# A change to a kernel

A Trainium2 kernel in raw Bass. Each change is traced through the code before it is run; then its result is given, and at the end why.

## The inputs

From the reference program:

~~~python
kernel_name = 'mk_gnn_preln_d1_gnn_r32_d9c630'
~~~

The reference program's inputs, by name, type and shape:

~~~text
x: float32 [500, 256]
src: int32 [16500]
dst: int32 [16500]
edge_attr_128: float32 [16500, 128]
edge_weight: float32 [16500]
L0_gnn_w1: float32 [256, 64]
L0_gnn_b1: float32 [64]
L0_gnn_kw1: float32 [128, 32]
L0_gnn_kb1: float32 [32]
L0_gnn_kw2: float32 [32, 4160]
L0_gnn_kb2: float32 [4160]
L0_gnn_w2: float32 [64, 256]
L0_gnn_b2: float32 [256]
L0_gnn_g_in: float32 [256]
L0_gnn_be_in: float32 [256]
L0_gnn_m_in: float32 [256]
L0_gnn_v_in: float32 [256]
L0_gnn_g_msg: float32 [64]
L0_gnn_be_msg: float32 [64]
L0_gnn_m_msg: float32 [64]
L0_gnn_v_msg: float32 [64]
L0_gnn_g_upd: float32 [64]
L0_gnn_be_upd: float32 [64]
L0_gnn_m_upd: float32 [64]
L0_gnn_v_upd: float32 [64]
L0_gnn_g_out: float32 [256]
L0_gnn_be_out: float32 [256]
L0_gnn_m_out: float32 [256]
L0_gnn_v_out: float32 [256]
~~~

## The kernel

This version passes the check below. Parts that the changes do not touch are left out, as marked.

~~~python
import concourse.bass as bass
from concourse import mybir
from contextlib import ExitStack
N, D, E, H, KH, DE = 500, 256, 16500, 64, 32, 128
P = 128
TILES = -(-E // P)
QT = 4
HT = QT // 2
GQ = 4
GT = QT * GQ
GROUPS = TILES // GT
assert TILES == GROUPS * GT + 1
FQUADS = GROUPS * GQ
QUADS = FQUADS + 1
PAIRS = 2 * FQUADS + 1
HALVES = 4
# ... lines 17 to 29 stand in the diff
    fp32, bf16, fp16, i32, u32 = (mybir.dt.float32, mybir.dt.bfloat16, mybir.dt.float16, mybir.dt.int32,
                                  mybir.dt.uint32)
    ALU = mybir.AluOpType
    ACT = mybir.ActivationFunctionType
    AX = mybir.AxisListType
    ds = bass.ds
    table = nc.dram_tensor("m_table", (2 * N, P), fp32).ap()
    with ExitStack() as ctx:
        def sb(name, shape, dt=fp32):
            return ctx.enter_context(nc.sbuf_tensor(name, shape, dt))
        def pb(name, shape, dt=fp32):
            return ctx.enter_context(nc.psum_tensor(name, shape, dt))
        def sem(name):
            return ctx.enter_context(nc.semaphore(name))
        xs = sb("xs", [NP, 2, 2, D])
        srcb = sb("srcb", [P, FQUADS * HT * P], fp16)
        srce = sb("srce", [P, TILES], i32)
        dste = sb("dste", [P, TILES], i32)
        tile_i = sb("tile_i", [P, TILES], i32)
        we = sb("we", [P, TILES])
        ea = sb("ea", [P, LEAD + 1, GT * P])
        ea_last = sb("ea_last", [P, P])
        w1s = sb("w1s", [P, 2, H])
        kw1s = sb("kw1s", [P, KH])
        kbd = sb("kbd", [P, CA, P])
        w2s = sb("w2s", [P, D])
# ... lines 56 to 62 stand in the diff
        sd = sb("sd", [P, 4])
        rs = sb("rs", [P, 4])
        nt = sb("nt", [P, 4])
        scl = sb("scl", [P, 4])
        bia = sb("bia", [P, 4])
        varo = sb("varo", [P, D])
        sdo = sb("sdo", [P, D])
        rso = sb("rso", [P, D])
        nto = sb("nto", [P, D])
        w2e = sb("w2e", [P, D])
        xb = sb("xb", [NP, 2, 2, D])
        st = sb("st", [NP, NC, 6])
        mv = sb("mv", [NP, NC, 2])
        lv = sb("lv", [NP, NC])
        lsd = sb("lsd", [NP, NC])
        lrs = sb("lrs", [NP, NC])
        lnt = sb("lnt", [NP, NC])
        lnb = sb("lnb", [NP, NC])
        h = sb("h", [NP, NC, D])
        lit = sb("lit", [P, 2, N])
        mt = sb("mt", [H, N])
        m3 = sb("m3", [NP, NC, 3, H], bf16)
        mrem = sb("mrem", [NP, NC, H])
        mrem2 = sb("mrem2", [NP, NC, H])
        mtab = sb("mtab", [NP, NC, 2, P])
        nid = sb("nid", [P, NC])
        par_i = sb("par_i", [P, TILES], i32)
        tpar_i = sb("tpar_i", [P, TILES], i32)
        par = sb("par", [P, TILES, 2])
        src2 = sb("src2", [P, TILES], i32)
        base = sb("base", [P, TILES])
        half_f = sb("half_f", [1, TILES + 3])
        half_i = sb("half_i", [1, TILES + 3], i32)
        rel = sb("rel", [P, TILES])
        off = sb("off", [P, TILES])
        off2 = sb("off2", [P, TILES])
# ... lines 99 to 129 stand in the diff
        h_ready = sem("h_ready")
        hT_ready = sem("hT_ready")
        li_ready = sem("li_ready")
        z_ready = sem("z_ready")
        mt_ready = sem("mt_ready")
        mT_ready = sem("mT_ready")
        m3_ready = sem("m3_ready")
        mtab_ready = sem("mtab_ready")
        table_sent = sem("table_sent")
        consts_ready = sem("consts_ready")
        bad_ready = sem("bad_ready")
        badsum_ready = sem("badsum_ready")
# ... lines 142 to 147 stand in the diff
        onehot_ready = sem("onehot_ready")
        front_done = sem("front_done")
        sm_ready = sem("sm_ready")
        rhs_ready = sem("rhs_ready")
        back_done = sem("back_done")
        prod_ready = sem("prod_ready")
        added = sem("added")
        sweep_done = sem("sweep_done")
        u_done = sem("u_done")
        updt_ready = sem("updt_ready")
        rows_ready = sem("rows_ready")
        w2e_ready = sem("w2e_ready")
        out_mm = sem("out_mm")
# ... lines 161 to 166 stand in the diff
            missed = eng.value_load(flag[0:1, 0:1], min_val=0, max_val=P)
            with eng.If(missed > 0):
                with eng.Fori(1, SWEEPS + 1) as s:
                    eng.wait_ge(sweep_done, s)
                    sweep(s)
                eng.wait_ge(sweep_done, SWEEPS + 1)
            eng.end_ifs()
# ... lines 174 to 200 stand in the diff
                sp.wait_ge(out_ready, 2 * c + 2)
                sp.dma_start(rows_of[:, c], outs[:, c]).then_inc(out_sent, 16)
# ... lines 203 to 232 stand in the diff
                            out=sg[:, slot, t, :], out_offset=None, in_=table,
                            in_offset=bass.IndirectOffsetOnAxis(ap=gfix[:, slot, t:t + 1].bitcast(u32), axis=0)
                        ).then_inc(gathered[slot], 16)
# ... lines 236 to 254 stand in the diff
                    gather(q)
                group(0, first=True)
                with pool.Fori(1, GROUPS - 1) as g:
                    group(g)
                group(GROUPS - 1, last=True)
# ... lines 260 to 272 stand in the diff
            act.wait_ge(scales_ready, 1)
            for c in range(NC):
                nc.scalar.activation(h[:, c, :], xs[:, c // 2, c % 2, :], ACT.Relu, scale=lrs[:, c:c + 1],
                                     bias=lnb[:, c:c + 1]).then_inc(h_ready, 1)
            act.wait_ge(scales_ready, 2)
            act.wait_ge(hT_ready, 1)
            for a in range(2):
                nc.scalar.activation(lit[:, a, :], pf[:, a, 0:N], ACT.Relu, scale=scl[:, a:a + 1],
                                     bias=bia[:, a:a + 1]).then_inc(li_ready, 1)
            act.wait_ge(z_ready, 1)
            nc.scalar.activation(mt[:], pa[0:H, 0, 0:N], ACT.Relu, scale=scl[0:H, 2:3],
                                 bias=bia[0:H, 2:3]).then_inc(mt_ready, 1)
# ... lines 285 to 294 stand in the diff
                        act.wait_ge(back_done, p0 + 2 * (qi - 1))
                    for t in range(HT):
                        for b in range(2):
                            ins = nc.scalar.activation(sm[:, pq, t, b, :], pf[:, pq, t * H:(t + 1) * H], ACT.Copy,
                                                       scale=par[:, ds(tile + t, 1), b])
                    ins.then_inc(sm_ready, 1)
                def take_products(qi, q, h, tiles=HT, first=False):
                    act.wait_ge(back_done, p0 + 2 * qi + (h + 1))
# ... lines 303 to 321 stand in the diff
            sweeps(act, sweep)
            act.wait_ge(u_done, 1)
            nc.scalar.activation(updt[:], pr[:, 0, 0:N // 2], ACT.Relu, scale=scl[:, 3:4],
                                 bias=bia[:, 3:4]).then_inc(updt_ready, 1)
        @block.vector
        def _(dve):
            done = [0]
            def step(ins):
                done[0] += 1
                ins.then_inc(dv, 1)
                dve.wait_ge(dv, done[0])
            def inverse_root(r, s, v, t):
                step(nc.vector.reciprocal(r, s))
                step(nc.vector.tensor_tensor(t, r, r, ALU.mult))
# ... lines 336 to 341 stand in the diff
            step(ins)
            for c in range(NC):
                ins = nc.vector.bn_aggr(mv[:, c, :], st[:, c, :])
            step(ins)
            step(nc.vector.tensor_scalar_add(lv[:], mv[:, :, 1], LN_EPS))
            dve.wait_ge(ld["cols"], 16)
            nc.vector.tensor_scalar_add(var[:], colp[:, 12:16], BN_EPS).then_inc(stats_ready, 1)
            dve.wait_ge(roots_ready, 1)
            dve.wait_ge(stats_ready, 1)
            inverse_root(lrs[:], lsd[:], lv[:], lnt[:])
            step(nc.vector.tensor_tensor(lnb[:], mv[:, :, 0], lrs[:], ALU.mult))
            nc.vector.tensor_scalar_mul(lnb[:], lnb[:], -1.0).then_inc(scales_ready, 1)
            inverse_root(rs[:], sd[:], var[:], nt[:])
            step(nc.vector.tensor_tensor(scl[:], colp[:, 0:4], rs[:], ALU.mult))
            step(nc.vector.tensor_copy(nt[:], colp[:, 8:12]))
            step(nc.vector.tensor_tensor(nt[:, 2:3], colp[:, 10:11], colp[:, 16:17], ALU.subtract))
            step(nc.vector.tensor_tensor(nt[:], nt[:], scl[:], ALU.mult))
            nc.vector.tensor_tensor(bia[:], colp[:, 4:8], nt[:], ALU.subtract).then_inc(scales_ready, 1)
# ... lines 360 to 370 stand in the diff
            step(nc.vector.tensor_copy(par[:, :, 1], par_i[:]))
            nc.vector.tensor_scalar(par[:, :, 0], par[:, :, 1], -1.0, 1.0, ALU.mult, ALU.add)
            nc.vector.tensor_scalar_mul(src2[:], srce[:], 2.0)
            step(nc.vector.tensor_single_scalar(tpar_i[:], tile_i[:], 1, op=ALU.bitwise_and))
            step(nc.vector.tensor_tensor(base[:], tile_i[:], tpar_i[:], ALU.subtract))
            step(nc.vector.tensor_scalar_mul(half_f[:, 0:TILES], base[0:1, :], 0.5))
            step(nc.vector.tensor_copy(half_i[:], half_f[:]))
            step(nc.vector.tensor_tensor(rel[:], dste[:], base[:], ALU.subtract))
            def slot_weights():
                for a in range(HALVES):
                    for b in range(2):
                        ins = nc.vector.scalar_tensor_tensor(out=wsel[:, :, b, a], in0=rel[:],
                                                             scalar=float(2 * a + b), in1=we[:],
                                                             op0=ALU.is_equal, op1=ALU.mult)
                return ins
            def half_weights():
                return nc.vector.tensor_tensor(wa[:], wsel[:, :, 0, :], wsel[:, :, 1, :], ALU.add)
            step(slot_weights())
            half_weights().then_inc(index_ready, 1)
            step(nc.vector.tensor_scalar_add(off[:], rel[:], -MID))
# ... lines 391 to 406 stand in the diff
            nc.vector.tensor_copy(mtab[:, :, 1, H:P], mp).then_inc(mtab_ready, 1)
            step(nc.vector.tensor_copy(m3[:, :, 0, :], mp))
            step(nc.vector.tensor_tensor(mrem[:], mp, m3[:, :, 0, :], ALU.subtract))
            step(nc.vector.tensor_copy(m3[:, :, 1, :], mrem[:]))
# ... lines 411 to 421 stand in the diff
            dve.wait_ge(cleared, 1)
            def sweep(s):
                f0, q0, p0, a0 = s * FQUADS, s * QUADS, s * PAIRS, s * TILES
                first_sweep = isinstance(s, int)
                def one_hot(qi, slot, chunks=range(NC), first=False):
                    if chunks[0] == 0 and not first:
                        dve.wait_ge(front_done, f0 + (qi - 3))
                    for c in chunks:
                        ins = nc.vector.tensor_scalar(oh[:, slot, c, :], srcb[0:NP, ds(qi * (HT * P), HT * P)],
                                                      nid[0:NP, c:c + 1], None, ALU.is_equal)
                    if chunks[-1] == NC - 1:
                        ins.then_inc(onehot_ready, 1)
                def outer(t0, qi, q, h, tiles=HT, first=False):
                    if h == 0:
                        dve.wait_ge(r_ready, q0 + (qi + 1))
                    if not first:
# ... lines 438 to 444 stand in the diff
                    dve.reg_load(regs[0:tiles], half_i[0:1, ds(t0, tiles)])
                    return [dve.snap(r, min_val=0, max_val=AW - HALVES) for r in regs[0:tiles]]
                def add(place, qi, q, t, first=False):
                    if t % HT == 0:
# ... lines 449 to 456 stand in the diff
                    for q in range(GQ):
                        qi, t0 = g * GQ + q, g * GT + q * QT
                        outers = 2 if not last or q < GQ - 2 else 1 if q == GQ - 2 else 0
                        one_hots = not last or q == 0
                        places = load_places(t0)
                        for t in range(QT):
                            add(places[t], qi, q, t, first and q == 0)
                            if t % HT == 0 and t // HT < outers:
                                outer(t0 + 2 * QT, qi + 2, q + 2, t // HT, HT if outers == 2 else 1)
# ... lines 466 to 472 stand in the diff
                    one_hot(q, q, first=True)
                for q in range(2):
                    for h in range(2):
# ... lines 476 to 482 stand in the diff
                    with dve.Fori(GROUPS - LEAD, GROUPS - 1) as g:
                        group(g)
                else:
                    with dve.Fori(1, GROUPS - 1) as g:
                        group(g)
                group(GROUPS - 1, last=True)
                add(load_places(TILES - 1, 1)[0], FQUADS, GQ, 0)
                dve.wait_ge(added, a0 + TILES)
            sweep(0)
            dve.sem_inc(sweep_done, 1)
            dve.wait_ge(flag_ready, 1)
            missed = dve.value_load(flag[0:1, 0:1], min_val=0, max_val=P)
            with dve.If(missed > 0):
                nc.vector.memset(am[:], 0.0)
                nc.vector.memset(base[:], float(-WIN))
                nc.vector.memset(half_f[:], float(-HALVES)).then_inc(win_step, 1)
                with dve.Fori(1, SWEEPS + 1) as s:
                    dve.wait_ge(sweep_done, s)
                    dve.wait_ge(win_step, s * 4 - 3)
                    nc.vector.tensor_scalar_add(half_f[:], half_f[:], float(HALVES))
                    nc.vector.tensor_scalar_add(base[:], base[:], float(WIN)).then_inc(win_step, 1)
# ... lines 504 to 512 left out
                    dve.sem_inc(sweep_done, 1)
            dve.end_ifs()
            dve.wait_ge(roots_ready, 2)
            inverse_root(rso[:], sdo[:], varo[:], nto[:])
            step(nc.vector.tensor_tensor(rso[:], rso[:], rowp[:, 0, :], ALU.mult))
            dve.wait_ge(ld["w2"], 32)
            nc.vector.tensor_tensor(w2e[:], w2s[:], rso[:], ALU.mult).then_inc(w2e_ready, 1)
            step(nc.vector.tensor_tensor(nto[:], rowp[:, 4, :], rowp[:, 2, :], ALU.subtract))
            step(nc.vector.tensor_tensor(nto[:], nto[:], rso[:], ALU.mult))
            step(nc.vector.tensor_tensor(nto[:], nto[:], rowp[:, 1, :], ALU.add))
            for c in range(NC):
                ins = nc.vector.tensor_tensor(xb[:, c // 2, c % 2, :], xs[:, c // 2, c % 2, :], nto[0:NP, :], ALU.add)
            step(ins)
            for c in range(NC):
                dve.wait_ge(out_mm, c + 1)
                nc.vector.tensor_tensor(outs[:, c // 2, c % 2, :], xb[:, c // 2, c % 2, :],
# ... lines 529 to 545 stand in the diff
                for a in range(2):
# ... lines 547 to 560 stand in the diff
                                          ident[0:H, 0:H])
            ins.then_inc(mT_ready, 1)
# ... lines 563 to 572 stand in the diff
                f0, q0, p0 = s * FQUADS, s * QUADS, s * PAIRS
                first_sweep = isinstance(s, int)
                def front(qi, slot, first=False):
                    pe.wait_ge(onehot_ready, f0 + (qi + 1))
                    if not first:
                        pe.wait_ge(sm_ready, f0 + (qi - 1))
                    pq = slot % 2
                    for t in range(HT):
                        for c in range(NC):
                            for part in range(3):
                                ins = nc.tensor.matmul(pf[:, pq, t * H:(t + 1) * H],
                                                       oh[:, slot, c, t * P:(t + 1) * P], m3[:, c, part, :],
                                                       start=c == 0 and part == 0, stop=c == NC - 1 and part == 2)
# ... lines 586 to 611 stand in the diff
                        if not (last and q == GQ - 1):
# ... lines 613 to 619 stand in the diff
                if first_sweep:
                    with pe.Fori(1, GROUPS - LEAD) as g:
                        group(g, edge=True)
                    with pe.Fori(GROUPS - LEAD, GROUPS - 1) as g:
                        group(g)
                else:
                    with pe.Fori(1, GROUPS - 1) as g:
                        group(g)
                group(GROUPS - 1, last=True)
# ... lines 629 to 638 stand in the diff
            pe.wait_ge(w2e_ready, 1)
            for c in range(2):
                for b in range(2):
                    nc.tensor.matmul(pa[0:NP, 2 * c + b, 0:D], updt[b * H:(b + 1) * H, c * NP:(c + 1) * NP],
                                     w2e[b * H:(b + 1) * H, :], start=True, stop=True).then_inc(out_mm, 1)
def kernel(x, src, dst, edge_attr_128, edge_weight, **params):
    import numpy as np
    import concourse.bacc as bacc
    from concourse import mybir as mb
    from concourse.bass_utils import run_bass_kernel_spmd
    p = {k[len("L0_gnn_"):]: np.asarray(v) for k, v in params.items()}
    src, dst, w = np.asarray(src), np.asarray(dst), np.asarray(edge_weight)
    pad = TILES * P - E
    src = np.concatenate([src, np.zeros(pad, src.dtype)])
    dst = np.concatenate([dst, np.repeat(dst[-1:], pad)])
    w = np.concatenate([w, np.zeros(pad, w.dtype)])
    kern = np.concatenate([p["kw2"], p["kb2"][None]]).reshape(C1, H + 1, H)
    wide = lambda v: np.concatenate([v, np.zeros(P - H, v.dtype)])
    twice = lambda v: np.concatenate([v, v])
    cols = [c for k in ("g", "be", "m", "v") for c in
            (p[k + "_in"][:P], p[k + "_in"][P:], wide(p[k + "_msg"]), twice(p[k + "_upd"]))] + [wide(p["b1"])]
    rows = [p[k + "_out"] for k in ("g", "be", "m", "v")] + [p["b2"], p["kb1"]]
    arrays = {
        "x": np.asarray(x),
        "src_row": src[:FQUADS * QT * P].reshape(FQUADS, 2, HT * P)[:, 1].reshape(1, -1),
        "src_col": src.reshape(TILES, P).T,
        "dst": dst.reshape(TILES, P).T,
        "tile_dst": dst[None, ::P],
        "w": w.reshape(TILES, P).T,
        "ea_t": np.concatenate([np.asarray(edge_attr_128), np.zeros((pad, DE), np.float32)]).T,
        "w1": p["w1"], "kw1": p["kw1"],
        "kmat": kern[:, 1:, :].transpose(2, 0, 1), "kmat0": kern[:, 0, :], "w2": p["w2"],
        "cols": np.stack(cols, axis=1), "rows": np.concatenate(rows)[None, :],
        "const": np.concatenate([np.eye(P), np.arange(P)[:, None]], axis=1).astype(np.float32),
# ... lines 673 to 676 left out
    args.append(nc.dram_tensor("out_x", (N, D), mb.dt.float32, kind="ExternalOutput").ap())
# ... lines 678 to 680 left out
~~~

## The check

Each version is built for the chip and then run in the instruction-level simulator with its race detector on. The run must end, and the outputs must be finite and agree with the reference within bounds. A version can fail by a data race, a semaphore race, a deadlock, NaN or inf, wrong values, a read of memory that it has not written, or a refusal by the build. The simulator fills memory that was never written with NaN and refuses most reads of bytes that still belong to an earlier tile. The race detector takes semaphore waits and drains, with what follows from them, as order. Queue order serves between TensorE's matmuls and transposes, except in the row-tile case below; on another engine it does not order a compute instruction's write after an earlier compute instruction's read, whatever the distance. It also counts as data races, when nothing orders them, two engines on one PSUM bank and 32-partition quadrant, reads included; two matmuls from different row tiles of one tiling mode into one bank and quadrant; and two Pool instructions in which different Q7 cores both read or both write the same 16 partitions, the cores being counted from each operand's start partition. A wait on an engine's compute instruction covers its earlier compute instructions. Most reads of SBUF or PSUM bytes last written under another tensor's name are refused, padding included.

## Change 1, to the kernel above

~~~diff
--- before.py
+++ after.py
@@ -17,13 +17,17 @@
 WIN = 2 * HALVES
 C1 = KH + 1
 RW = HALVES * C1
-TW = RW + 2 * HALVES
-CA = C1 + 2
+TW = RW + WIN
+ODD_B, MAIN, EVEN_B = 0, 2, C1 + 2
+CA = EVEN_B + 2
 AW = N // 2 + HALVES - 1
 NC, NP = 4, N // 4
 SWEEPS = -(-N // WIN)
-EARLY = 2
-LEAD = 3
+LEAD = 4
+BEFORE = LEAD + 1
+EDGE_STEPS = BEFORE + FQUADS - LEAD * GQ
+SRC_PARTS = (3 * GQ, 10, 10)
+assert sum(SRC_PARTS) == FQUADS
 BN_EPS = LN_EPS = 1e-5
 MID = (WIN - 1) / 2
 def gnn_kernel(nc, x, src_row, src_col, dst, tile_dst, w, ea_t, w1, kw1, kmat, kmat0, w2, cols, rows, const, out):
@@ -56,7 +60,6 @@
         colp = sb("colp", [P, 17])
         rowp = sb("rowp", [P, 5, D])
         kb1b = sb("kb1b", [P, KH])
-        kb1n = sb("kb1n", [P, KH])
         cst = sb("cst", [P, P + 1])
         ident, pcol = cst[:, 0:P], cst[:, P:P + 1]
         var = sb("var", [P, 4])
@@ -99,31 +102,34 @@
         worst = sb("worst", [P, 1])
         bad = sb("bad", [P, 1])
         ones = sb("ones", [P, 1])
+        root_of_one = sb("root_of_one", [P, 1])
         flag = sb("flag", [1, 1], i32)
         wsel = sb("wsel", [P, TILES, 2, HALVES])
         wa = sb("wa", [P, TILES, HALVES])
-        rsb = sb("rsb", [P, TILES, KH])
-        rq = sb("rq", [P, GQ, QT, C1])
+        rsb = sb("rsb", [P, TILES, C1])
+        rq = sb("rq", [P, GQ, QT, H])
         oh = sb("oh", [NP, GQ, NC, HT * P], bf16)
         sg = sb("sg", [P, GQ, HT, P])
         sm = sb("sm", [P, 2, HT, 2, H])
         gfix = sb("gfix", [P, GQ, HT], i32)
         rhs = sb("rhs", [P, 2, QT, C1, HALVES])
-        prod = sb("prod", [P, GQ, HT, TW])
+        prod = sb("prod", [P, GQ, HT * TW])
         am = sb("am", [P, CA, AW])
-        updt = sb("updt", [P, N // 2])
-        outs = sb("outs", [NP, 2, 2, D])
+        updt = lit[:, 0, 0:N // 2]
+        outs = h[:].rearrange("p (c b) d -> p c b d", b=2)
         pf = pb("pf", [P, 2, 512])
         pr = pb("pr", [P, 2, 512])
         pa = pb("pa", [P, 4, 512])
-        ld = {k: sem("ld_" + k) for k in ("x", "src0", "src1", "srce", "dst", "tile", "w", "w1", "kw1", "k", "w2",
+        ld = {k: sem("ld_" + k) for k in ("x", "src0", "src1", "src2", "srce", "dst", "tile", "w", "w1", "kw1", "k", "w2",
                                           "cols", "rows", "kb1", "cst", "ea_last")}
-        ea_pre = [sem(f"ea_pre{i}") for i in range(LEAD)]
+        ea_first = [sem(f"ea_first{i}") for i in range(GQ)]
+        ea_pre = [sem(f"ea_pre{i}") for i in range(1, LEAD)]
         ea_in = [sem(f"ea_in{i}") for i in range(GQ)]
         gathered = [sem(f"gathered{i}") for i in range(GQ)]
         dv = sem("dv")
         win_step = sem("win_step")
         cleared = sem("cleared")
+        ones_ready = sem("ones_ready")
         stats_ready = sem("stats_ready")
         roots_ready = sem("roots_ready")
         scales_ready = sem("scales_ready")
@@ -142,6 +148,7 @@
         flag_ready = sem("flag_ready")
         index_ready = sem("index_ready")
         index_fixed = sem("index_fixed")
+        gather_may_start = sem("gather_may_start")
         edge_done = sem("edge_done")
         edge_taken = sem("edge_taken")
         r_ready = sem("r_ready")
@@ -161,6 +168,10 @@
         out_ready = sem("out_ready")
         out_sent = sem("out_sent")
         block = ctx.enter_context(nc.Block())
+        def steps_taken(qi, edge):
+            if not edge:
+                return EDGE_STEPS
+            return max(BEFORE + qi - 2, BEFORE) if isinstance(qi, int) else qi + (BEFORE - 2)
         def sweeps(eng, sweep):
             sweep(0)
             eng.wait_ge(flag_ready, 1)
@@ -174,27 +185,32 @@
         @block.sync
         def _(sp):
             sp.dma_start(xs[:], x.rearrange("(c p b) d -> p c b d", p=NP, b=2)).then_inc(ld["x"], 16)
+            sp.dma_start(kw1s[:], kw1).then_inc(ld["kw1"], 16)
             sp.dma_start(colp[:], cols).then_inc(ld["cols"], 16)
-            sp.dma_start(cst[:], const).then_inc(ld["cst"], 16)
-            sp.dma_start(kw1s[:], kw1).then_inc(ld["kw1"], 16)
+            for q in range(GQ):
+                sp.dma_start(ea[:, 0, q * QT * P:(q + 1) * QT * P],
+                             ea_t[:, q * QT * P:(q + 1) * QT * P]).then_inc(ea_first[q], 16)
             sp.dma_start(w1s[:], w1.rearrange("(a p) k -> p a k", p=P)).then_inc(ld["w1"], 16)
-            for g in range(LEAD):
-                sp.dma_start(ea[:, g, :], ea_t[:, g * GT * P:(g + 1) * GT * P]).then_inc(ea_pre[g], 16)
             sp.dma_start(ea_last[:], ea_t[:, (TILES - 1) * P:]).then_inc(ld["ea_last"], 16)
+            for g in range(1, LEAD):
+                sp.dma_start(ea[:, g, :], ea_t[:, g * GT * P:(g + 1) * GT * P]).then_inc(ea_pre[g - 1], 16)
             def load_quad(g, q):
                 col = g * (GT * P) + q * (QT * P)
                 sp.dma_start(ea[:, LEAD, q * QT * P:(q + 1) * QT * P],
                              ea_t[:, ds(col, QT * P)]).then_inc(ea_in[q], 16)
+            sp.wait_ge(table_sent, 16)
             for q in range(GQ):
                 load_quad(LEAD, q)
             sp.wait_ge(cleared, 2)
             for b in range(2):
-                sp.dma_start(kbd[b * H:(b + 1) * H, 0:C1, b * H:(b + 1) * H], kmat).then_inc(ld["k"], 16)
-                sp.dma_start(kbd[0:C1, C1 + b, b * H:(b + 1) * H], kmat0).then_inc(ld["k"], 16)
+                to = slice(b * H, (b + 1) * H)
+                sp.dma_start(kbd[to, MAIN:MAIN + C1, to], kmat).then_inc(ld["k"], 16)
+                sp.dma_start(kbd[0:C1, EVEN_B + b, to], kmat0).then_inc(ld["k"], 16)
+                sp.dma_start(kbd[H:H + C1, ODD_B + b, to], kmat0).then_inc(ld["k"], 16)
                 sp.dma_start(w2s[b * H:(b + 1) * H, :], w2).then_inc(ld["w2"], 16)
             with sp.Fori(LEAD, GROUPS - 1) as g:
                 for q in range(GQ):
-                    sp.wait_ge(edge_done, g * GQ + (q + 2))
+                    sp.wait_ge(edge_done, g * GQ + (q + (BEFORE - LEAD * GQ + 1)))
                     load_quad(g + 1, q)
             rows_of = out.rearrange("(c p b) d -> p c b d", p=NP, b=2)
             for c in range(2):
@@ -203,30 +219,24 @@
             sp.wait_ge(out_sent, 32)
         @block.gpsimd
         def _(pool):
-            half = LEAD * GQ * HT * P
-            pool.dma_start(srcb[:, 0:half], src_row[:, 0:half].to_broadcast([P, half])).then_inc(ld["src0"], 16)
-            pool.dma_start(srcb[:, half:],
-                           src_row[:, half:].to_broadcast([P, FQUADS * HT * P - half])).then_inc(ld["src1"], 16)
+            def load_src(part):
+                cols = slice(sum(SRC_PARTS[:part]) * HT * P, sum(SRC_PARTS[:part + 1]) * HT * P)
+                pool.dma_start(srcb[:, cols], src_row[:, cols].to_broadcast([P, SRC_PARTS[part] * HT * P])
+                               ).then_inc(ld[f"src{part}"], 16)
+            load_src(0)
             nc.gpsimd.memset(am[:], 0.0).then_inc(cleared, 1)
             nc.gpsimd.memset(kbd[:], 0.0).then_inc(cleared, 1)
             pool.wait_ge(consts_ready, 1)
             def sweep(s):
                 q0, p0 = s * QUADS, s * PAIRS
                 first_sweep = isinstance(s, int)
-                def fix_indices(t0, qi, slot, tiles=HT, first=False):
-                    if not first:
-                        pool.wait_ge(back_done, p0 + 2 * (qi - 3) - 1)
+                def fix_indices(t0, slot, tiles=HT):
                     nc.gpsimd.tensor_tensor(gfix[:, slot, 0:tiles], src2[:, ds(t0, tiles)], par_i[:, ds(t0, tiles)],
                                             ALU.add).then_inc(index_fixed, 1)
-                def make_r(t0, qi, slot, fixed, tiles=QT, first=False):
-                    if first_sweep:
-                        pool.wait_ge(edge_taken, QUADS if tiles == 1 else qi + 2)
+                def wait_to_gather(qi, first=False):
+                    pool.wait_ge(index_fixed, q0 + (qi + 1))
                     if not first:
-                        pool.wait_ge(back_done, p0 + 2 * (qi - 3))
-                    pool.wait_ge(index_fixed, q0 + fixed)
-                    nc.gpsimd.tensor_tensor(rq[:, slot, 0:tiles, 0:KH], rsb[:, ds(t0, tiles), :],
-                                            kb1b[:].unsqueeze(1).to_broadcast([P, tiles, KH]),
-                                            ALU.add).then_inc(r_ready, 1)
+                        pool.wait_ge(back_done, p0 + 2 * (qi - 4) + 1)
                 def gather(slot, tiles=HT):
                     for t in range(tiles):
                         pool.indirect_dma_start(
@@ -236,19 +246,21 @@
                 def group(g, first=False, last=False):
                     for q in range(GQ):
                         qi, t0 = g * GQ + q, g * GT + q * QT
-                        slot, tiles = (q + 3) % GQ, HT
-                        if last and q > 0:
-                            tiles = 1 if q == 1 else 0
-                        if tiles:
-                            fix_indices(t0 + 3 * QT, qi + 3, slot, tiles, first and q == 0)
-                        if not (last and q == GQ - 1):
-                            make_r(t0 + 2 * QT, qi + 2, (q + 2) % GQ, qi + 4 if tiles else QUADS,
-                                   1 if last and q == GQ - 2 else QT, first and q < 2)
-                        gather(slot, tiles)
-                for q in range(GQ - 1):
-                    fix_indices(q * QT, q, q, first=True)
-                for q in range(2):
-                    make_r(q * QT, q, q, GQ - 1, first=True)
+                        if last and q > 1:
+                            continue
+                        wait_to_gather(qi + 3, first and q == 0)
+                        if last and q == 1:
+                            pool.sem_inc(gather_may_start, 1)
+                        else:
+                            pool.wait_ge(gathered[q], s * (GROUPS * 16 * HT + 16 * (q == 0)) + (g + 1) * (16 * HT))
+                            fix_indices(t0 + GQ * QT, q, 1 if last else HT)
+                        gather((q + 3) % GQ, 1 if last and q == 1 else HT)
+                        if first and first_sweep and q < 2:
+                            load_src(q + 1)
+                for q in range(GQ):
+                    fix_indices(q * QT, q)
+                wait_to_gather(GQ - 1, first=True)
+                pool.sem_inc(gather_may_start, 1)
                 if first_sweep:
                     pool.wait_ge(table_sent, 16)
                 for q in range(GQ - 1):
@@ -260,13 +272,14 @@
             sweeps(pool, sweep)
         @block.scalar
         def _(act):
+            act.dma_start(cst[:], const).then_inc(ld["cst"], 16)
             act.dma_start(srce[:], src_col).then_inc(ld["srce"], 16)
             act.dma_start(dste[:], dst).then_inc(ld["dst"], 16)
             act.dma_start(tile_i[:], tile_dst.to_broadcast([P, TILES])).then_inc(ld["tile"], 16)
             act.dma_start(we[:], w).then_inc(ld["w"], 16)
             act.dma_start(kb1b[:], rows[:, 5 * D:].to_broadcast([P, KH])).then_inc(ld["kb1"], 16)
-            act.dma_start(rowp[:].rearrange("p a d -> p (a d)"),
-                          rows[:, 0:5 * D].to_broadcast([P, 5 * D])).then_inc(ld["rows"], 16)
+            act.wait_ge(ones_ready, 1)
+            nc.scalar.activation(root_of_one[:], ones[:], ACT.Sqrt)
             act.wait_ge(stats_ready, 1)
             nc.scalar.activation(lsd[:], lv[:], ACT.Sqrt)
             nc.scalar.activation(sd[:], var[:], ACT.Sqrt).then_inc(roots_ready, 1)
@@ -285,10 +298,19 @@
             act.wait_ge(mtab_ready, 1)
             act.dma_start(table.rearrange("(c p b2 b) k -> p c (b2 b k)", c=2, b2=2, b=2),
                           mtab[:].rearrange("p (c b2) b k -> p c (b2 b k)", c=2)).then_inc(table_sent, 16)
+            act.dma_start(rowp[:].rearrange("p a d -> p (a d)"),
+                          rows[:, 0:5 * D].to_broadcast([P, 5 * D])).then_inc(ld["rows"], 16)
             act.wait_ge(rows_ready, 1)
             nc.scalar.activation(sdo[:], varo[:], ACT.Sqrt).then_inc(roots_ready, 1)
             def sweep(s):
                 f0, p0, t0 = s * FQUADS, s * PAIRS, s * TILES
+                first_sweep = isinstance(s, int)
+                def take_r(tile, qi, slot, steps, tiles=QT, first=False):
+                    act.wait_ge(edge_taken, steps)
+                    if not first:
+                        act.wait_ge(back_done, p0 + 2 * (qi - 3))
+                    nc.scalar.activation(rq[:, slot, 0:tiles, 0:C1], rsb[:, ds(tile, tiles), :],
+                                         ACT.Relu).then_inc(r_ready, 1)
                 def place_messages(qi, tile, pq, first=False):
                     act.wait_ge(front_done, f0 + (qi + 1))
                     if not first:
@@ -303,19 +325,29 @@
                     if not first:
                         act.wait_ge(added, t0 + QT * (qi - 1))
                     slot = 2 * (q % 2) + h
-                    nc.scalar.copy(prod[:, slot, 0:tiles, :].rearrange("p t n -> p (t n)"),
-                                   pa[:, slot, 0:tiles * TW]).then_inc(prod_ready, 1)
-                def group(g, first=False, last=False):
+                    nc.scalar.copy(prod[:, slot, 0:tiles * TW], pa[:, slot, 0:tiles * TW]).then_inc(prod_ready, 1)
+                def group(g, first=False, last=False, edge=False):
                     for q in range(GQ):
                         qi, tile = g * GQ + q, g * GT + q * QT
                         if not (last and q == GQ - 1):
                             place_messages(qi + 1, tile + QT + HT, (q + 1) % 2, first and q == 0)
+                        if not (last and q == GQ - 1):
+                            take_r(tile + 2 * QT, qi + 2, (q + 2) % GQ, steps_taken(qi, edge),
+                                   1 if last and q == GQ - 2 else QT, first and q < 2)
                         for h in range(2):
                             take_products(qi, q, h, first=first and q < 2)
+                for q in range(2):
+                    take_r(q * QT, q, q, BEFORE, first=True)
                 place_messages(0, HT, 0, first=True)
-                group(0, first=True)
-                with act.Fori(1, GROUPS - 1) as g:
-                    group(g)
+                group(0, first=True, edge=first_sweep)
+                if first_sweep:
+                    with act.Fori(1, GROUPS - LEAD) as g:
+                        group(g, edge=True)
+                    with act.Fori(GROUPS - LEAD, GROUPS - 1) as g:
+                        group(g)
+                else:
+                    with act.Fori(1, GROUPS - 1) as g:
+                        group(g)
                 group(GROUPS - 1, last=True)
                 take_products(FQUADS, GQ, 0, 1)
             act.wait_ge(index_ready, 1)
@@ -336,6 +368,7 @@
                 step(nc.vector.tensor_tensor(t, t, v, ALU.mult))
                 step(nc.vector.tensor_scalar(t, t, -0.5, 1.5, ALU.mult, ALU.add))
                 step(nc.vector.tensor_tensor(r, r, t, ALU.mult))
+            nc.vector.memset(ones[:], 1.0).then_inc(ones_ready, 1)
             dve.wait_ge(ld["x"], 16)
             for c in range(NC):
                 ins = nc.vector.bn_stats(st[:, c, :], xs[:, c // 2, c % 2, :])
@@ -360,11 +393,10 @@
             dve.wait_ge(ld["cst"], 16)
             for c in range(NC):
                 nc.vector.tensor_scalar(nid[:, c:c + 1], pcol, 2.0, float(2 * NP * (c // 2) + c % 2), ALU.mult, ALU.add)
-            nc.vector.memset(ones[:], 1.0)
             nc.vector.memset(mtab[:], 0.0)
             nc.vector.memset(half_f[:], 0.0)
-            nc.vector.memset(pa[:, 2:4, 0:HT * TW], 0.0)
-            step(nc.vector.memset(rq[:, :, :, KH:C1], 1.0))
+            nc.vector.memset(rsb[:, :, KH:C1], 1.0)
+            step(nc.vector.memset(rq[:], 0.0))
             for k in ("srce", "dst", "tile", "w"):
                 dve.wait_ge(ld[k], 16)
             step(nc.vector.tensor_single_scalar(par_i[:], dste[:], 1, op=ALU.bitwise_and))
@@ -391,16 +423,14 @@
             step(nc.vector.tensor_tensor(off2[:], off[:], off[:], ALU.mult))
             step(nc.vector.reduce_max(worst[:], off2[:], AX.X))
             nc.vector.tensor_scalar(bad[:], worst[:], MID * MID + 0.5, None, ALU.is_gt).then_inc(bad_ready, 1)
+            dve.sem_inc(consts_ready, 1)
+            def take_edge_layer(t0, number, bank, tiles=QT):
+                dve.wait_ge(edge_done, number + 1)
+                nc.vector.tensor_tensor(
+                    rsb[:, ds(t0, tiles), 0:KH], pr[:, bank, 0:tiles * KH].rearrange("p (t c) -> p t c", c=KH),
+                    kb1b[:].unsqueeze(1).to_broadcast([P, tiles, KH]), ALU.add).then_inc(edge_taken, 1)
             dve.wait_ge(ld["kb1"], 16)
-            step(nc.vector.tensor_scalar_mul(kb1n[:], kb1b[:], -1.0))
-            dve.sem_inc(consts_ready, 1)
-            def take_edge_layer(t0, order, pq, tiles=QT):
-                dve.wait_ge(edge_done, order + 1)
-                nc.vector.tensor_tensor(
-                    rsb[:, ds(t0, tiles), :], pr[:, pq, 0:tiles * KH].rearrange("p (t c) -> p t c", c=KH),
-                    kb1n[:].unsqueeze(1).to_broadcast([P, tiles, KH]), ALU.max).then_inc(edge_taken, 1)
-            for i in range(EARLY):
-                take_edge_layer(i * QT, i, i % 2)
+            take_edge_layer(0, 0, 0, GT)
             dve.wait_ge(mT_ready, 1)
             mp = pa[0:NP, 1, 0:NC * H].rearrange("p (c k) -> p c k", k=H)
             nc.vector.tensor_copy(mtab[:, :, 0, 0:H], mp)
@@ -411,11 +441,10 @@
             step(nc.vector.tensor_tensor(mrem2[:], mrem[:], m3[:, :, 1, :], ALU.subtract))
             nc.vector.tensor_copy(m3[:, :, 2, :], mrem2[:]).then_inc(m3_ready, 1)
             dve.wait_ge(badsum_ready, 1)
-            step(nc.vector.tensor_copy(flag[:], pa[0:1, 0, 0:1]))
-            nc.vector.memset(pa[:, 0:2, 0:HT * TW], 0.0).then_inc(flag_ready, 1)
-            for i in range(EARLY, LEAD * GQ):
-                take_edge_layer(i * QT, i, i % 2)
-            take_edge_layer((TILES - 1), LEAD * GQ, (LEAD * GQ) % 2, 1)
+            nc.vector.tensor_copy(flag[:], pa[0:1, 0, 0:1]).then_inc(flag_ready, 1)
+            for g in range(1, LEAD):
+                take_edge_layer(g * GT, g, g % 2, GT)
+            take_edge_layer(TILES - 1, LEAD, LEAD % 2, 1)
             dve.wait_ge(ld["rows"], 16)
             nc.vector.tensor_scalar_add(varo[:], rowp[:, 3, :], BN_EPS).then_inc(rows_ready, 1)
             regs = [dve.alloc_register(f"half{t}") for t in range(QT)]
@@ -438,7 +467,7 @@
                         dve.wait_ge(back_done, p0 + 2 * (qi - 2) + (h + 1))
                     at = slice(h * HT, h * HT + tiles)
                     nc.vector.tensor_tensor(
-                        rhs[:, q % 2, at], rq[:, q % GQ, at].unsqueeze(3).to_broadcast([P, tiles, C1, HALVES]),
+                        rhs[:, q % 2, at], rq[:, q % GQ, at, 0:C1].unsqueeze(3).to_broadcast([P, tiles, C1, HALVES]),
                         wa[:, ds(t0 + h * HT, tiles), :].unsqueeze(2).to_broadcast([P, tiles, C1, HALVES]),
                         ALU.mult).then_inc(rhs_ready, 1)
                 def load_places(t0, tiles=QT):
@@ -449,8 +478,9 @@
                         dve.wait_ge(prod_ready, p0 + 2 * qi + (t // HT + 1))
                     if not (first and t == 0 and first_sweep):
                         dve.wait_ge(added, a0 + QT * qi + t)
-                    win = am[:, :, ds(place, HALVES)]
-                    got = prod[:, 2 * (q % 2) + t // HT, t % HT, :]
+                    blocks = slice(ODD_B, EVEN_B) if t % 2 else slice(MAIN, CA)
+                    win = am[:, blocks, ds(place, HALVES)]
+                    got = prod[:, 2 * (q % 2) + t // HT, t % HT * TW:(t % HT + 1) * TW]
                     nc.vector.tensor_tensor(win, win, got.rearrange("p (c a) -> p c a", a=HALVES),
                                             ALU.add).then_inc(added, 1)
                 def group(g, first=False, last=False, edge=False):
@@ -466,7 +496,7 @@
                             if t % HT == 1 and one_hots:
                                 one_hot(qi + 3, (q + 3) % GQ, range(t - 1, t + 1), first and q == 0)
                         if edge:
-                            take_edge_layer(t0 + LEAD * GT, qi + (LEAD * GQ + 1), (q + 1) % 2)
+                            take_edge_layer(t0 + LEAD * GT, qi + BEFORE, (q + BEFORE) % 2)
                 if first_sweep:
                     dve.wait_ge(ld["src0"], 16)
                 for q in range(GQ - 1):
@@ -476,7 +506,8 @@
                         outer(q * QT, q, q, h, first=True)
                 group(0, first=True, edge=first_sweep)
                 if first_sweep:
-                    dve.wait_ge(ld["src1"], 16)
+                    for part in (1, 2):
+                        dve.wait_ge(ld[f"src{part}"], 16)
                 if first_sweep:
                     with dve.Fori(1, GROUPS - LEAD) as g:
                         group(g, edge=True)
@@ -529,17 +560,19 @@
                                         pa[0:NP, c, 0:D], ALU.add).then_inc(out_ready, 1)
         @block.tensor
         def _(pe):
-            def edge_layer(order, ea_quad, pq, tiles=QT, first=False):
-                if not first:
-                    pe.wait_ge(edge_taken, order - 1)
+            def edge_layer(number, ea_tiles, bank, first_tile=0, tiles=QT):
+                if not isinstance(number, int) or number >= 2:
+                    pe.wait_ge(edge_taken, number - 1)
                 for t in range(tiles):
-                    ins = nc.tensor.matmul(pr[:, pq, t * KH:(t + 1) * KH], ea_quad[:, t * P:(t + 1) * P], kw1s[:],
-                                           start=True, stop=True)
-                ins.then_inc(edge_done, 1)
-            def early_edge_layer(i):
-                if i % GQ == 0:
-                    pe.wait_ge(ea_pre[i // GQ], 16)
-                edge_layer(i, ea[:, i // GQ, (i % GQ) * QT * P:(i % GQ + 1) * QT * P], i % 2, first=i < 2)
+                    ins = nc.tensor.matmul(pr[:, bank, (first_tile + t) * KH:(first_tile + t + 1) * KH],
+                                           ea_tiles[:, t * P:(t + 1) * P], kw1s[:], start=True, stop=True)
+                return ins
+            def first_quad(q):
+                pe.wait_ge(ea_first[q], 16)
+                return edge_layer(0, ea[:, 0, q * QT * P:(q + 1) * QT * P], 0, q * QT)
+            pe.wait_ge(ld["kw1"], 16)
+            first_quad(0)
+            first_quad(1)
             pe.wait_ge(ld["cst"], 16)
             for c in range(NC):
                 pe.wait_ge(h_ready, c + 1)
@@ -547,14 +580,13 @@
                     ins = nc.tensor.transpose(pf[:, a, c * NP:(c + 1) * NP], h[:, c, a * P:(a + 1) * P],
                                               ident[0:NP, 0:NP])
             ins.then_inc(hT_ready, 1)
+            first_quad(2)
             pe.wait_ge(ld["w1"], 16)
             for a in range(2):
                 pe.wait_ge(li_ready, a + 1)
                 ins = nc.tensor.matmul(pa[0:H, 0, 0:N], w1s[:, a, :], lit[:, a, :], start=a == 0, stop=a == 1)
             ins.then_inc(z_ready, 1)
-            pe.wait_ge(ld["kw1"], 16)
-            for i in range(EARLY):
-                early_edge_layer(i)
+            first_quad(3).then_inc(edge_done, 1)
             pe.wait_ge(mt_ready, 1)
             for c in range(NC):
                 ins = nc.tensor.transpose(pa[0:NP, 1, c * H:(c + 1) * H], mt[:, c * NP:(c + 1) * NP],
@@ -563,10 +595,11 @@
             pe.wait_ge(consts_ready, 1)
             pe.wait_ge(bad_ready, 1)
             nc.tensor.matmul(pa[0:1, 0, 0:1], bad[:], ones[:], start=True, stop=True).then_inc(badsum_ready, 1)
-            for i in range(EARLY, LEAD * GQ):
-                early_edge_layer(i)
+            for g in range(1, LEAD):
+                pe.wait_ge(ea_pre[g - 1], 16)
+                edge_layer(g, ea[:, g, :], g % 2, tiles=GT).then_inc(edge_done, 1)
             pe.wait_ge(ld["ea_last"], 16)
-            edge_layer(LEAD * GQ, ea_last, (LEAD * GQ) % 2, 1)
+            edge_layer(LEAD, ea_last, LEAD % 2, tiles=1).then_inc(edge_done, 1)
             pe.wait_ge(m3_ready, 1)
             pe.wait_ge(flag_ready, 1)
             def sweep(s):
@@ -586,26 +619,29 @@
                     ins.then_inc(front_done, 1)
                 def back(g, qi, q, tiles=QT, first=False):
                     pq, slot = q % 2, q % GQ
-                    for t in range(tiles):
-                        h = t // HT
-                        if t == 0:
+                    for h in range(-(-tiles // HT)):
+                        n = min(tiles, HT)
+                        if h == 0:
                             visits = (g + 1) * (16 * HT) if tiles == QT else GROUPS * 16 * HT + 16
                             pe.wait_ge(gathered[slot], s * (GROUPS * 16 * HT + 16 * (slot == 0)) + visits)
-                        if t == HT:
+                            pe.wait_ge(r_ready, q0 + (qi + 1))
+                        else:
                             pe.wait_ge(sm_ready, f0 + (qi + 1))
-                        if t % HT == 0:
-                            pe.wait_ge(rhs_ready, p0 + 2 * qi + (h + 1))
-                        if t % HT == 0 and not first:
+                        pe.wait_ge(rhs_ready, p0 + 2 * qi + (h + 1))
+                        if not first:
                             pe.wait_ge(prod_ready, p0 + 2 * qi + (h - 3))
-                        bank = pa[:, 2 * pq + h, (t % HT) * TW:(t % HT + 1) * TW]
-                        messages = sg[:, slot, t, :] if h == 0 else sm[:, pq, t - HT].rearrange("p b k -> p (b k)")
-                        nc.tensor.matmul(bank[:, 0:RW], messages, rhs[:, pq, t].rearrange("p c a -> p (c a)"),
-                                         start=True, stop=True)
-                        ins = nc.tensor.matmul(bank[0:C1, RW:TW], rq[:, slot, t, :],
-                                               wsel[:, ds(g * GT + (q * QT + t), 1), :, :]
-                                               .rearrange("p t b a -> p (t b a)"), start=True, stop=True)
-                        if t % HT == HT - 1 or t == tiles - 1:
-                            ins.then_inc(back_done, 1)
+                        bank = pa[:, 2 * pq + h, :]
+                        for i in range(n):
+                            messages = sg[:, slot, i, :] if h == 0 else sm[:, pq, i].rearrange("p b k -> p (b k)")
+                            at = i * (RW + 2 * WIN)
+                            nc.tensor.matmul(bank[:, at:at + RW], messages,
+                                             rhs[:, pq, h * HT + i].rearrange("p c a -> p (c a)"),
+                                             start=True, stop=True)
+                        nc.tensor.matmul(bank[:, RW:RW + n * WIN],
+                                         rq[:, slot, h * HT:(h + 1) * HT, :].rearrange("p t c -> p (t c)"),
+                                         wsel[:, ds(g * GT + (q * QT + h * HT), n), :, :]
+                                         .rearrange("p t b a -> p (t b a)"),
+                                         start=True, stop=True).then_inc(back_done, 1)
                 def group(g, first=False, last=False, edge=False):
                     for q in range(GQ):
                         qi = g * GQ + q
@@ -613,7 +649,8 @@
                             front(qi + 1, (q + 1) % GQ, first=first and q == 0)
                         if edge:
                             pe.wait_ge(ea_in[q], (g + 1) * 16)
-                            edge_layer(qi + (LEAD * GQ + 1), ea[:, LEAD, q * QT * P:(q + 1) * QT * P], (q + 1) % 2)
+                            edge_layer(qi + BEFORE, ea[:, LEAD, q * QT * P:(q + 1) * QT * P],
+                                       (q + BEFORE) % 2).then_inc(edge_done, 1)
                         back(g, qi, q, first=first and q < 2)
                 front(0, 0, first=True)
                 group(0, first=True, edge=first_sweep)
@@ -629,10 +666,10 @@
                 back(GROUPS - 1, FQUADS, GQ, 1)
             sweeps(pe, sweep)
             pe.wait_ge(sweep_done, 1)
-            pe.wait_ge(ld["k"], 64)
+            pe.wait_ge(ld["k"], 96)
             for c in range(CA):
-                rows_in = P if c < C1 else C1
-                ins = nc.tensor.matmul(pr[:, 0, 0:N // 2], kbd[0:rows_in, c, :], am[0:rows_in, c, 0:N // 2],
+                rows = slice(H, H + C1) if c < MAIN else slice(0, P if c < EVEN_B else C1)
+                ins = nc.tensor.matmul(pr[:, 0, 0:N // 2], kbd[rows, c, :], am[rows, c, 0:N // 2],
                                        start=c == 0, stop=c == CA - 1)
             ins.then_inc(u_done, 1)
             pe.wait_ge(updt_ready, 1)
~~~

### Trace

1. Hunks in order.
   - Constants: TW=132+8=140, blocks ODD_B=0, MAIN=2, EVEN_B=35, CA=37, LEAD=4, BEFORE=5, EDGE_STEPS=5+32-16=21, SRC_PARTS 12+10+10=32.
   - Buffers: `kb1n` goes; `rsb` becomes 33 wide, `rq` 64 wide, `prod` flat; `updt` is a view of `lit`, `outs` a view of `h`.
   - Semaphores: `ea_first`, `ones_ready` and `gather_may_start` are new.
   - SP: loads are reordered, with a wait on `table_sent`; `kmat0` is also loaded at rows 64..96.
   - Pool: `make_r` goes, index fixing runs four quads ahead, `srcb` loads in three parts.
   - ACT: `take_r`, an early Sqrt, and a moved `rowp` load.
   - DVE: `pa` memsets go, edge takes cover 16 tiles, `add` picks blocks by parity.
   - PE: group-wide edge layers, one bias matmul per half, odd-row matmuls at the end.

2. Space. ea=40960, am=37·253·4=37444, kbd=18944, rsb=17028, srcb=16384, oh=8192, rowp=5120, five D-wide tensors=5120, prod=4480, rhs=4224, wsel=4128.
   - xs, xb, h, mtab, rq and sg are 4096 each=24576. lit=4000, wa=2064, sm=2048, mrem pair=2048, mt=2000, m3=1536.
   - Twelve tensors of 516 (cst included)=6192; par=1032; half_f and half_i=1056; w2s=1024; w1s and ea_last=1024; kw1s and kb1b=256; small ones about 440.
   - The total is about 211320 against 208 KiB=212992. Rounding each tensor to 32 bytes adds about 840, giving about 212160. It fits, narrowly; the Trainium skill (SBUF page) calls 208 KiB approximate.

3. Product layout. Is every PSUM column read also written? In `back`, `at = i * (RW + 2 * WIN)` puts the mains at 0..132 and 148..280. The bias matmul writes 132..148 on 128 partitions, since `rq[:, slot, h*HT:(h+1)*HT, :]` is 2·64 columns. ACT copies 0:280.
   - Tile 0 gets 0:140 = 33 main blocks + 2 bias blocks = `slice(MAIN, CA)`. Tile 1 gets 140:280 = 2 bias + 33 main = `slice(ODD_B, EVEN_B)`. Both have 35 blocks.
   - The last quad has n=1: it writes 0:140 and copies `tiles * TW`=140. The removed memsets covered nothing still needed.

4. Bias meaning. Partitions 0..32 of columns 132..140 hold tile 0 against its weights; partitions 64..96 of 140..148 hold tile 1. Cross terms fall on other rows. The final loop takes rows 64..96 for c<2 and 0..32 for c≥35, matching the loads `kbd[H:H+C1, ODD_B + b, to]`. Could the cross terms be NaN? `rq` is memset to 0 and later holds finite values, including tile 1 of the last quad (stale from quad 28). They stay finite and unread.

5. Final accumulation into `pr[:, 0]`: c=0,1 use the row tile at 64, c=35,36 the one at 0, both of 64-row mode, in one bank. The full 128-row matmuls c=2..34 lie between, in another mode, so queue order gives odd, full, even. The concern is answered by `rows = slice(H, H + C1) if c < MAIN ...`, which places all 33 mains between. K=33 at partition 64 starts at a legal position; both operands start there.

6. Edge layers. Number 0: four `first_quad`s into bank 0, columns 0..512, with the increment on the last. Numbers 1,2,3 use banks 1,0,1; number 4 is the last tile in bank 0. `pe.wait_ge(edge_taken, number - 1)`: 2 waits for 1, 3 for 2, 4 for 3.
   - In group 0, quad 0 is number 5, bank 1, waiting for 4. Quad 15 is number 20, bank 0, waiting for 19, and `edge_done` ends at 21.
   - DVE's takes match: g=1..3, then `TILES - 1`, then qi+5. SP reload at g=4,q=0 waits for 16-10=6, which is number 5 finished. `ea_in` gets 1+3 loads against (g+1)·16 up to 64.

7. `take_r`. Quads 0 and 1 wait for 5 steps. At qi=3 the wait is 6, met by DVE's quad 0. At qi=16 it is 21: DVE's quad 15 must finish, which needs `take_r(17)`, products of 15 and PE's quad 15, all ahead of ACT's qi=16. No cycle.
   - Slot reuse: quad 4 waits `back_done` 2·(4-3)=2, quad 0 complete, which transitively covers the DVE `outer` reads. Last: qi=30 takes tile 120+8=128 into slot 0. PE now waits `r_ready` itself.
   - Column 32 of `rsb` is memset to 1.0 and Relu keeps it. The new relu(pr+kb1) equals the old max(pr,-kb1)+kb1.

8. Pool. Index fixes number 4+28+1=33=QUADS. Gathers: 0..2, then quad qi+3; last q=0 gives quad 31, q=1 the single tile in slot 0.
   - `wait_to_gather(qi + 3)` needs qi+4 fixes; exactly 4+qi precede it. At qi=29 it needs 33, met by the q=0 fix.
   - `sg` reuse waits `back_done` 2(qi-1)+1, the half that reads `sg`. `gfix` slot q is rewritten only after `gathered[q]` reaches 32(g+1), and the next gather on that slot is issued later, so no other increment can meet the wait. `gather_may_start` has no wait and cannot race or block.
   - Source parts: in group 0 the one-hots reach quad 6 of the 12 loaded; DVE then waits for src1 and src2.

9. Moved signals. `dve.sem_inc(consts_ready, 1)` now follows an unwaited `bad`. Everything Pool needs lies before `step(... worst ...)`, and PE waits `bad_ready` for `bad`. `ones` is written first, with the later `step` waits covering it. `kb1b` is now read only after `dve.wait_ge(ld["kb1"], 16)`.

10. `pa` banks. In the sweep, bank 0 is rewritten only after `flag_ready`. Bank 1's last DVE read, `mrem`, precedes `m3_ready`, for which PE waits. Banks 2 and 3 have no earlier user.

11. Aliases. ACT writes `updt` after `u_done`, later on PE than its reads of `lit`; the tensor name is the same. DVE writes `outs` after `out_mm`, later than PE's transposes of `h`, and those waited for `h_ready`. Ordered.

12. Start-up deadlock. SP waits `table_sent` only after x, kw1, ea, w1 and ea_pre are issued; `cst` comes from ACT before its first wait. DVE's first edge take needs `first_quad(3)`, which needs `li_ready`; the scales behind it come earlier on DVE. The `rowp` load follows `mtab_ready`, which DVE signals before waiting for rows. No cycle.

13. Weighing: no fault was found. The riskiest new accesses are the odd-row matmuls sharing a bank with the even ones, closed by the full-array mains between them, and the SBUF total, which leaves under 1 KiB after 32-byte rounding. The forecast is that the version passes.

Verdict before the run: it passes the check (chance of passing: 82 in 100).

### Result

The version failed with a data race.

~~~text
PsumBankConflict: PSUM bank conflict (core 0): PE WRITE(pr) and the earlier PE WRITE(pr) both use PSUM bank 2, partitions 0-31, and nothing orders them: the earlier instruction is PE instruction #1108 and engine PE is only synchronized with PE instructions through #1106. PSUM collision: two Tensor Engine matmuls from different row tiles (stationary operands at SBUF partitions 64 and 0, tiling mode 64x128) write the same PSUM bank quadrant (partitions 0-127 and 0-127) without ordering. The PE array runs different row tiles of one tiling mode concurrently; on trn2 this is NRT error 1004 (PSUM_COLLISION) at 4 or more fp32 columns per matmul and silently wrong sums at 1-2 columns.
Prior Instruction I-5940 :  PE Matmult out=[dt.float32@pr_set:[[1024, 128], [1, 250]]] in=[dt.float32@am_set+599357:[[9361, 33], [1, 250]], dt.float32@kbd_set+303232:[[4736, 33], [1, 128]]] start_tensor_calc=False stop_tensor_calc=False tile_size=(64, 128) tile_position=(64, 0) 
Current Instruction I-5974 :  PE Matmult out=[dt.float32@pr_set:[[1024, 128], [1, 250]]] in=[dt.float32@am_set+8855:[[9361, 33], [1, 250]], dt.float32@kbd_set+4480:[[4736, 33], [1, 128]]] start_tensor_calc=False stop_tensor_calc=False tile_size=(64, 128) tile_position=(0, 0) 
Prior Instruction Traceback:
  File 
~~~

## Trying a fix

The message names two PE writes of `pr` in PSUM bank 2. Its prior instruction starts at `am` offset 599357 = 64·9361 + 253, so it is block c=1 at partition 64. The current one starts at 8855 = 35·253, block c=35 at partition 0. Both have K=33 and tiling mode 64x128, with tile positions (64, 0) and (0, 0). The 33 mains between them carry no wait, and queue order does not serve across these two row tiles, so step 5's argument fails. The change set this off with `rows = slice(H, H + C1) if c < MAIN ...`. A repair can supply a wait or a drain, or put all 37 matmuls in one row tile. Full operands do the latter: `kbd` is memset to 0 outside its loaded blocks, so the cross terms in `am` meet zeros. The four output matmuls, in row tiles 0 and 64, already use separate banks.

~~~diff
--- before.py
+++ after.py
@@ -669,6 +669,5 @@
             pe.wait_ge(ld["k"], 96)
             for c in range(CA):
-                rows = slice(H, H + C1) if c < MAIN else slice(0, P if c < EVEN_B else C1)
-                ins = nc.tensor.matmul(pr[:, 0, 0:N // 2], kbd[rows, c, :], am[rows, c, 0:N // 2],
+                ins = nc.tensor.matmul(pr[:, 0, 0:N // 2], kbd[:, c, :], am[:, c, 0:N // 2],
                                        start=c == 0, stop=c == CA - 1)
             ins.then_inc(u_done, 1)
~~~

All 37 matmuls become full 128-row ones in one row tile, so queue order serves for bank 2. The matmul count, the waits and the SBUF total stay. The newly read `am` rows are memset to 0 and then receive sums of finite products, because `rq` is zero-filled; the matching `kbd` rows are zero. The remaining risk is a non-finite cross term, or a second fault in the output part behind this message, such as the `updt` and `outs` views. Chance of passing: 90 in 100.

The patched version passed the check.

The pass confirms that the row-tile conflict is gone and that no second fault the check can see stands behind it; the patched version was not run on a chip. It cures the fault and gives up the 33-row operands of blocks 0, 1, 35 and 36. Ending the use of the tile at 64 is enough, so full height for blocks 0 and 1 alone would also remove the pair, as blocks 35 and 36 would then be the only ones in 64-row mode.

## Why change 1 failed

The rule comes from the check: queue order orders TensorE's matmuls and transposes, except two matmuls from different row tiles of one tiling mode into one bank and quadrant, and what else serves there is a semaphore wait or a drain, with what follows from it. Matmuls of another tiling mode in between are neither.

Before the change `rows_in = P if c < C1 else C1` started every operand of this loop at partition 0, so its short matmuls had one row tile and queue order served.

Chip harm is unclear. The Trainium skill (PSUM page) leaves the ordering of row tiles to software, yet its TensorE page says that matmuls start and complete in program order. Whether 33 full-array matmuls keep the pair apart on a chip was not measured.

The trace in hindsight. Step 5 went wrong. It found both row tiles, both in 64-row mode and one bank, then closed the question with "in another mode, so queue order gives odd, full, even". That matmuls of another tiling mode order the two sides was assumed. The check excepts this row-tile case from queue order and names no mode in between that restores it. Between the `ld["k"]` wait and `u_done` the loop contains no wait or drain, which the printed code showed. Step 13 then named this same access among its riskiest and cited the same unsupported closure.

Step 4's account of the cross terms holds: they are finite, which is why the patched version may read them against zeros of `kbd`. Its word "unread" holds only for the final matmuls, and only in the failing version: in both versions ACT copies the cross terms and DVE adds them into `am`. The space total in step 2 was not the obstacle: the version built and ran to this conflict.

To carry over. When a change makes matmuls into one PSUM bank and quadrant use different row tiles of one tiling mode, whether or not they accumulate, look for a semaphore wait or a drain between the row tiles, and do not count intervening full-array matmuls as order for this checker. Zero-padding the stationary operand to full height, with finite data in the matching moving rows, avoids the row tile altogether.
